# A change to a kernel

A Trainium2 kernel in raw Bass. Each change is traced through the code before it is run; then its result is given, and at the end why.

## The inputs

The reference program's inputs, by name, type and shape:

~~~text
x: float32 [8, 256, 128]
ctx_768: float32 [8, 256, 96]
L0_xattn_W_Q: float32 [128, 128]
L0_xattn_W_K: float32 [96, 128]
L0_xattn_W_V: float32 [96, 128]
L0_xattn_W_O: float32 [128, 128]
L0_xattn_ln_lat_g: float32 [128]
L0_xattn_ln_lat_b: float32 [128]
L0_xattn_ln_in_g: float32 [96]
L0_xattn_ln_in_b: float32 [96]
L0_ffn_W_r: float32 [128, 128]
L0_ffn_W_k: float32 [128, 128]
L0_ffn_W_v: float32 [128, 128]
L0_ffn_mu_r: float32 [128]
L0_ffn_mu_k: float32 [128]
L1_xattn_Wq: float32 [128, 128]
L1_xattn_bq: float32 [128]
L1_xattn_Wk: float32 [96, 128]
L1_xattn_bk: float32 [128]
L1_xattn_Wv: float32 [96, 128]
L1_xattn_bv: float32 [128]
L1_xattn_W1: float32 [128, 256]
L1_xattn_b1: float32 [256]
L1_xattn_W2: float32 [256, 128]
L1_xattn_b2: float32 [128]
L1_ffn_router_w: float32 [8, 128]
L1_ffn_w_gate: float32 [8, 256, 128]
L1_ffn_w_up: float32 [8, 256, 128]
L1_ffn_w_down: float32 [8, 128, 256]
L2_xattn_Wq: float32 [128, 128]
L2_xattn_bq: float32 [128]
L2_xattn_Wk: float32 [96, 128]
L2_xattn_bk: float32 [128]
L2_xattn_Wv: float32 [96, 128]
L2_xattn_bv: float32 [128]
L2_xattn_Wo: float32 [128, 128]
L2_xattn_bo: float32 [128]
L2_ffn_ln_g: float32 [128]
L2_ffn_ln_b: float32 [128]
L2_ffn_rW: float32 [128, 8]
L2_ffn_rb: float32 [8]
L2_ffn_W1: float32 [8, 128, 256]
L2_ffn_b1: float32 [8, 256]
L2_ffn_W2: float32 [8, 256, 128]
L2_ffn_b2: float32 [8, 128]
L3_xattn_ln1_g: float32 [128]
L3_xattn_ln1_b: float32 [128]
L3_xattn_ln2_g: float32 [96]
L3_xattn_ln2_b: float32 [96]
L3_xattn_Wq: float32 [128, 128]
L3_xattn_bq: float32 [128]
L3_xattn_Wk: float32 [96, 128]
L3_xattn_bk: float32 [128]
L3_xattn_Wv: float32 [96, 128]
L3_xattn_bv: float32 [128]
L3_xattn_Wo: float32 [128, 128]
L3_xattn_bo: float32 [128]
L3_ffn_gate_w: float32 [8, 128]
L3_ffn_w1: float32 [8, 128, 128]
L3_ffn_w2: float32 [8, 128, 128]
L3_ffn_w3: float32 [8, 128, 128]
L3_ffn_w1s: float32 [1, 128, 128]
L3_ffn_w2s: float32 [1, 128, 128]
L3_ffn_w3s: float32 [1, 128, 128]
~~~

## The kernel

This version passes the check below. Parts that the changes do not touch are left out, as marked.

~~~python
from contextlib import ExitStack
import math
import concourse.bass as bass
from concourse import mybir
import numpy as np
F32 = mybir.dt.float32
BF16 = mybir.dt.bfloat16
I32 = mybir.dt.int32
ALU = mybir.AluOpType
ACT = mybir.ActivationFunctionType
AX = mybir.AxisListType.X
P = 128
B = 8
T = 256
D = 128
C = 96
NT = B * T // P
EPS = 1e-5
NBLK = 4
BLK = B * T // NBLK
BT = BLK // P
# ... lines 22 to 30 left out
PACKS = {
    "consts": [("ident", 128), ("index", 8), ("upper", 128), ("iota", 128), ("earlier", 64), ("fulls", 8)],
# ... lines 33 to 39 left out
    "att3": [("wq", 128), ("wk", 128), ("wv", 128), ("bq", 1), ("bk", 1), ("bv", 128), ("wo", 128), ("bo", 128),
# ... lines 41 to 49 left out
SORTED = ("moe1", "moe3")
EXPERT = {"moe1": 768, "moe3": 384}
PART = {"moe1": (range(0, 8), range(8, NT)), "moe3": (range(0, 6), range(6, 12), range(12, NT))}
NORMED = {"moe1": (range(0, 8), range(8, 14), range(14, NT)), "moe3": PART["moe3"]}
# ... lines 54 to 57 left out
TILES = {s: tuple(part_tiles(tiles) for tiles in PART[s]) for s in SORTED}
PART_AT = {s: tuple(sum(TILES[s][:g]) for g in range(len(PART[s]))) for s in SORTED}
ALL_TILES = {s: sum(TILES[s]) for s in SORTED}
MOST_TILES = max(ALL_TILES.values())
MOST_TOKENS = max(len(tiles) for s in SORTED for tiles in PART[s])
# ... lines 63 to 65 left out
SORT_STEPS = {"stats": ((-1, 3), (2, 3)), "rstd": ((-1, 4), (2, 4)), "norm": ((-1, 8), (2, 6)), "logits": (-1, 15),
              "top": (0, 1), "exp": (0, 2), "first": (0, 4), "second": (0, 6), "mark": (0, 8), "rank": (0, 9),
              "place": (0, 11), "weigh": (1, 12), "load": (2, 6)}
TURN_STEPS = ((-1, 10), (-1, 12), (2, 13), (2, 15))
TURNED_STEPS = ((-1, 11), (-1, 13), (3, 0), (3, 1))
SEND_FROM = 14
ZERO_STEPS = range(-14, -2)
# ... lines 73 to 84 stand in the diff
IN_FLIGHT = 3
REGISTERS = 3
SEND_TILE = 5
FETCH_TILE = 25
ROW_BEATS = {8: [1, 2, 3, 4, 4, 5, 5, 6], 16: [1 + u for u in range(16)]}
# ... lines 90 to 99 left out
MIX_BEATS = {"stats": (5, 5), "rstd": (6, 6), "norm": (7, 10), "turn": (3, 5), "turned": (4, 6), "rk": (6, 10), "gate": (7, 11),
             "gated": (5, 6), "mixed": (6, 7)}
CHAIN = ("turn", "finish", "turn_o", "ot", "proj", "hid", "proj2", "residual")
CHAIN_BEATS = {8: (1, 2, 4, 5, 6, None, None, 7), 16: (1, 2, 4, 5, 6, 7, 9, 10)}
H = HEADS
PER_BATCH = {s: (1, 8) for s in ATT}
PER_MIX = {"ffn0": (1, 8)}
ALL_ATT = {s: (1, 8) for s in (*ATT, "att3")}
AT_ONCE = ("moe1", "moe2", "att3", "moe3")
GROUPS = {s: PART[s] if s in SORTED else (range(0, NT - BT), range(NT - BT, NT)) for s in ("moe1", "moe2", "att3", "moe3")}
# ... lines 110 to 112 left out
PER_PART = {s: (len(PART[s]), 1) for s in SORTED}
CHUNKED = {s: (len(CHUNKS[s]), 1) for s in SORTED}
EVENTS = {
# ... lines 116 to 120 left out
    "zt_psum": {**PER_BATCH, **{s: (4, 1) for s in AT_ONCE}, **CHUNKED, "att3": (8, 1)},
    "zt_ready": {**PER_BATCH, **{s: (4, 1) for s in AT_ONCE}, **CHUNKED, "att3": (8, 1)},
    "x_plus": {"moe2": (2, 1)},
    "x_updated": {**ALL_ATT, "moe2": (8, 4), "moe3": (1, 4)},
    "joined": {s: (NT, 1) for s in SORTED},
# ... lines 126 to 133 left out
    "xb_ready": {s: (1, 8) for s in ("att1", "att2", "att3")},
# ... lines 135 to 164 left out
    "s_psum": {"att3": (1, 8)},
    "smax_ready": {"att3": (1, 8)},
    "nbias_ready": {"att3": (1, 8)},
    "p_ready": {"att3": (1, 8)},
    "rden_ready": {"att3": (1, 8)},
    "pt_psum": {"att3": (1, 8)},
    "pt_ready": {"att3": (1, 8)},
    "pv_psum": {"att3": (1, 8)},
    "logits_psum": {s: (len(GROUPS[s]), 1) for s in MOE},
    "route_steps": {s: (n, 1) for s, n in ROUTE_STEPS.items()},
    "route_exp_in": {s: (len(GROUPS[s]), 1) for s in MOE},
    "route_exp": {s: (len(GROUPS[s]), 1) for s in MOE},
# ... lines 177 to 221 left out
def build(nc, args, out):
    counts = Counts()
    done = counts.done
    with ExitStack() as ctx:
# ... lines 226 to 299 left out
        shared_gate, shared_h = (stack[2][:, :, :, :].rearrange("p h a t -> p (h a t)").bitcast(F32)
# ... lines 301 to 312 left out
        place = sb("place", [P, 2, MOST_TOKENS])
# ... lines 314 to 336 left out
        gathered = [nc.dram_tensor(f"gathered_{g}", (TILES["moe1"][g] * P, D), F32, kind="Internal").ap() for g in range(2)]
        averaged = {(s, g): nc.dram_tensor(f"outputs_{s}_{g}", (TILES[s][g] * P, D), F32, kind="Internal").ap()
                    for s in SORTED for g in range(len(PART[s]))}
# ... lines 340 to 348 left out
        def max_chain(link):
            return lambda s: [row_beats(s)[-1] + MAX_CHAIN[H[s]]["split turn copy".split().index(link)]]
        def head_number(s, a, u):
            return B * sum(H[t] for t in ATT[:ATT.index(s)]) + a * H[s] + u
# ... lines 353 to 358 left out
        def buf(s, b):
            return (B * ATT.index(s) + b) % 3
# ... lines 361 to 375 left out
        def due(flow, step, u, role, beats):
            tail, total = step[0], B * len(FLOWS[flow])
            lag, at = "pmad".index(role), 0
# ... lines 379 to 391 left out
        def chain(link):
            def beats(s):
                k = CHAIN_BEATS[H[s]][CHAIN.index(link)]
# ... lines 395 to 421 left out
        def turn_event(s, i):
            return 4 if s == "att3" and i == 3 else i
        def context_event(i):
            return 4 + i if i else 3
# ... lines 426 to 432 stand in the diff
            n = B * ATT.index(s) + b - back
            return (ATT[n // B], n % B) if n >= 0 else None
        def valid(b):
            return 0 <= b < B
        def wait(eng, name, stage, b, k=None):
            value = done(name, stage, b, k)
            if isinstance(value, int) and value <= 0:
                return
            eng.wait_ge(sem[name], value)
        def before(stage):
            names = [s for s in STAGES if s != "ffn0"]
            return names[names.index(stage) - 1] if names.index(stage) else None
        def after(stage):
            return STAGES[STAGES.index(stage) + 1]
        def wait_x(eng, stage):
            prev = before(stage)
            if prev:
                eng.wait_ge(sem["x_updated"], done("x_updated", prev, 99))
        def uses(s, b):
            return [st for st in ATT for i in range(B)
                    if buf(st, i) == buf(s, b) and (ATT.index(st), i) <= (ATT.index(s), b)]
# ... lines 454 to 459 left out
        def part_of(s, j):
            return [g for g in range(len(PART[s])) if j >= PART_AT[s][g]][-1]
        def table_of(s, g):
            return gathered[g % 2]
        def serial(s, j):
            return sum(ALL_TILES[t] for t in SORTED[:SORTED.index(s)]) + j
        def ring(s, j, n):
            return serial(s, j) % n, 16 * (serial(s, j) // n + 1)
        def loads_of(s):
            heads, j = [], 0
            while j < ALL_TILES[s]:
                alone = j + 1 in (*PART_AT[s], ALL_TILES[s]) or serial(s, j) % AHEAD == AHEAD - 1
# ... lines 472 to 474 left out
        def arrival(s, j):
            head = [h for h, _ in loads_of(s) if h <= j][-1]
            i = serial(s, head) % AHEAD
            same = [h for t in SORTED[:SORTED.index(s) + 1] for h, _ in loads_of(t)
                    if serial(t, h) % AHEAD == i and serial(t, h) <= serial(s, head)]
            return i, 16 * len(same)
        def sending(s, t, k):
            n = (SORTED.index(s) * NT + t) * 2 + k
            return n % IN_FLIGHT, 16 * (n // IN_FLIGHT + 1)
        def sends_of(s, t, i):
            return 16 * len(range(i, (SORTED.index(s) * NT + t) * 2, IN_FLIGHT))
        def fetched(s, t, k):
            n = (SORTED.index(s) * NT + t) * 2 + k
            return n % BACK, 16 * (n // BACK + 1)
        def wait_outputs(eng, s, g):
            for j in range(PART_AT[s][g] + TILES[s][g] - KEPT, PART_AT[s][g] + TILES[s][g]):
# ... lines 491 to 498 left out
        def _(sp):
# ... lines 500 to 510 left out
            for s in ("moe1", "att2", "att3"):
                sp.dma_start(pack[s][:, 0:cols[s]], args[s]).then_inc(loaded[s], 16)
            def load_tile(s, j):
                g, (i, landed) = part_of(s, j), ring(s, j, AHEAD)
                if j == PART_AT[s][g]:
# ... lines 516 to 520 left out
                if j + n > AHEAD:
                    wait(sp, "taken_psum", s, 0, j + n - 1 - AHEAD)
                at = (j - PART_AT[s][g]) * P
# ... lines 524 to 580 left out
            sp.wait_ge(sem["x_updated"], done("x_updated", "moe2", 99))
            sp.dma_start(pack["moe3"][:, 0:cols["moe3"]], args["moe3"]).then_inc(loaded["moe3"], 16)
            pass_tiles("moe3")
            for blk in range(NBLK):
                wait(sp, "x_updated", "moe3", blk)
                wait(sp, "joined", "moe3", 0, (blk + 1) * BT - 1)
                sp.dma_start(out.rearrange("(n p) d -> p n d", p=P)[:, blk * BT:(blk + 1) * BT, :],
                             x_sb[:, blk * BT:(blk + 1) * BT, :]).then_inc(stored, 16)
            sp.wait_ge(stored, 16 * NBLK)
        @block.vector
        def _(dve):
# ... lines 592 to 599 left out
            def take_stats(s, n, context):
# ... lines 601 to 603 left out
                if s == "att2":
                    wait(dve, "joined", before(s), 0, 2 * n + 1)
# ... lines 606 to 631 left out
            def stats_all(s, g, tiles):
                if tiles[-1] == NT - 1:
                    wait_x(dve, s)
                elif before(s) in MOE:
                    wait(dve, "x_updated", before(s), tiles[-1] // BT, E - 1)
                else:
                    wait(dve, "x_updated", before(s), tiles[-1] // 2)
# ... lines 639 to 648 left out
            def apply_all(s, g, tiles):
                wait(dve, "moments_ready", s, 0, g)
                wait(dve, "rstd_ready", s, 0, g)
                wait(dve, "zt_psum", before(s), 99)
                for t in tiles:
                    last = dve.tensor_scalar(z[:, t, :], x_sb[:, t, :], moments[:, t, 0:1], rstd[:, 0, t:t + 1],
                                             ALU.subtract, ALU.mult)
                    if t in [chunk[-1] for chunk in chunks_of(s)]:
                        last.then_inc(sem["z_ready"], 1)
            def plus_norm(s, g):
                tiles = GROUPS[s][g]
                wait(dve, "zt_psum", s, 0, tiles[-1] // BT)
# ... lines 661 to 676 left out
            def residual(s, d):
# ... lines 678 to 682 left out
                dve.tensor_tensor(x_sb[:, 2 * d:2 * d + 2, :],
                                  ps[:, ND, 2 * D:4 * D].rearrange("p (t c) -> p t c", t=2), base, ALU.add)\
                    .then_inc(sem["x_updated"], 1)
# ... lines 686 to 788 left out
            def mix_take_stats(f):
                s = "ffn0"
                wait(dve, "x_updated", "att0", f)
# ... lines 792 to 817 left out
            def batch_stats(b, last_of=None):
                wait(dve, "x_updated", "att3", b)
# ... lines 820 to 824 left out
            def single_head():
# ... lines 826 to 829 left out
                for step in range(B + 2):
# ... lines 831 to 865 left out
                    if valid(d):
                        wait(dve, "proj_psum", s, d)
                        wait(dve, "xb_ready", s, d)
                        dve.tensor_tensor(x_sb[:, 2 * d:2 * d + 2, :], ps[:, 6, 0:2 * D].rearrange("p (t c) -> p t c", t=2),
                                          xb[:, :, :], ALU.add).then_inc(sem["x_updated"], 1)
# ... lines 871 to 895 left out
            def route_logits(s, g):
                chain, over, idx, lgg, rtg, rsg, wg = router_of(s, g)
                lp = logits_at(s, GROUPS[s][g]).rearrange("p (n e) -> p n e", e=E)
                wait(dve, "logits_psum", s, 0, g)
                if s == "moe2":
                    rb = par(s, "rb").unsqueeze(1).to_broadcast([P, len(GROUPS[s][g]), E])
                    chain(dve.tensor_tensor(lgg, lp, rb, ALU.add))
                else:
                    chain(dve.tensor_copy(lgg, lp))
                chain(dve.tensor_reduce(rsg[0], lgg, AX, ALU.max))
                dve.tensor_tensor(rtg[0], lgg, over(rsg[0]), ALU.subtract).then_inc(sem["route_exp_in"], 1)
            def route_pick(s, g, rounds=(0, 1), piece=None):
                chain, over, idx, e_all, rtg, rsg, wg = router_of(s, g)
                for r in rounds:
                    src = e_all if r == 0 else rtg[0]
                    if piece != 1:
                        if r == 0:
                            wait(dve, "route_exp", s, 0, g)
                            chain(dve.tensor_reduce(rsg[0], e_all, AX, ALU.add))
                            chain(dve.reciprocal(rsg[3], rsg[0]))
                        chain(dve.tensor_reduce(rsg[1], src, AX, ALU.max))
                        chain(dve.tensor_tensor(rtg[1], src, over(rsg[1]), ALU.is_equal))
                    if piece != 0:
                        chain(dve.tensor_tensor(rtg[1], rtg[1], idx, ALU.mult))
                        chain(dve.tensor_reduce(rsg[2], rtg[1], AX, ALU.min))
                        chain(dve.tensor_tensor(rtg[2 - r], over(rsg[2]), idx, ALU.is_equal))
                        if r == 0:
                            chain(dve.scalar_tensor_tensor(out=rtg[0], in0=rtg[2], scalar=-2.0, in1=e_all,
                                                           op0=ALU.mult, op1=ALU.add))
            def route_weights(s, g):
                chain, over, idx, e_all, rtg, rsg, wg = router_of(s, g)
                chain(dve.tensor_tensor(rtg[2], rtg[2], rtg[1], ALU.add))
                chain(dve.tensor_tensor(rtg[2], rtg[2], e_all, ALU.mult))
                if s == "moe3":
                    dve.tensor_tensor(wg, rtg[2], over(rsg[3]), ALU.mult).then_inc(sem["weights_ready"], 1)
                else:
                    chain(dve.tensor_tensor(rtg[2], rtg[2], over(rsg[3]), ALU.mult))
                    chain(dve.tensor_reduce(rsg[0], rtg[2], AX, ALU.add))
                    if s == "moe2":
                        chain(dve.tensor_scalar(rsg[0], rsg[0], 1e-8, None, ALU.max))
                    chain(dve.reciprocal(rsg[1], rsg[0]))
                    dve.tensor_tensor(wg, rtg[2], over(rsg[1]), ALU.mult).then_inc(sem["weights_ready"], 1)
                assert s in SORTED or steps_taken[s] == (g + 1) * ROUTE_STEPS[s] // 2
                assert s in SORTED or steps_taken["moe1"] == ROUTE_STEPS["moe1"], steps_taken
                wait(dve, "weights_ready", s, 0, g)
            def mark_picks(s, g):
                chain, over, idx, e_all, rtg, rsg, wg = router_of(s, g)
                if g:
                    wait(dve, "ranks_psum", s, 0, g - 1)
                n = len(GROUPS[s][g])
                dve.tensor_copy(picks[:, 0, 0:n, :], rtg[2])
                dve.tensor_tensor(picks16[:, 0:n, :], rtg[2], rtg[1], ALU.add).then_inc(sem["picked"], 1)
                chain(dve.tensor_copy(picks[:, 1, 0:n, :], rtg[1]))
            def place_tokens(s, g, part):
                chain, over, idx, e_all, rtg, rsg, wg = router_of(s, g)
                tiles, at = GROUPS[s][g], lists_of(s)
                n, ts = len(tiles), slice(tiles[0], tiles[-1] + 1)
# ... lines 953 to 956 left out
                ends = flat(at, 2048 + 320, TILES[s][g], E)
                ended = flat(at, 2048 + 560, TILES[s][g])
                if part == 0:
# ... lines 960 to 968 left out
                if part == 1:
# ... lines 970 to 972 left out
                    chain(dve.tensor_reduce(place[:, :, 0:n], each, AX, ALU.add))
                    dve.tensor_copy(placed[:, :, ts], place[:, :, 0:n]).then_inc(sem["placed_ready"], 1)
                if part == 2:
                    chain(dve.tensor_tensor(each, picked, wg.unsqueeze(1).to_broadcast([P, 2, n, E]), ALU.mult))
                    chain(dve.tensor_reduce(share[:, :, ts], each, AX, ALU.add))
                if part == 3:
                    chain(dve.tensor_tensor(full[:, 2, :], full[:, 0, :], full[:, 1, :], ALU.add))
                    chain(dve.tensor_tensor(ends, full[:, 2, :].unsqueeze(1).to_broadcast([P, TILES[s][g], E]),
                                            par("consts", "iota")[:, 0:TILES[s][g]].unsqueeze(2).to_broadcast([P, TILES[s][g], E]),
                                            ALU.is_le))
                    chain(dve.tensor_reduce(ended, ends, AX, ALU.add))
                    dve.tensor_scalar(expert_at[:, PART_AT[s][g]:PART_AT[s][g] + TILES[s][g]], ended, float(E - 1), float(EXPERT[s]),
                                      ALU.min, ALU.mult).then_inc(sem["experts_ready"], 1)
            def scale_rows(s, g):
                tiles = GROUPS[s][g]
                ts = slice(tiles[0], tiles[-1] + 1)
                for k in range(2):
                    last = dve.tensor_tensor(rows_of[:, k, ts, :], z[:, ts, :],
                                             share[:, k, ts].unsqueeze(2).to_broadcast([P, len(tiles), D]), ALU.mult)
                last.then_inc(sem["rows_scaled"], 1)
            def join_outputs(s, t):
                for k in range(2):
# ... lines 995 to 1001 stand in the diff
                        last = dve.scalar_tensor_tensor(out=x_sb[:, t, :], in0=back[:, n, :], scalar=share[:, k, t:t + 1],
                                                        in1=x_sb[:, t, :], op0=ALU.mult, op1=ALU.add)
                    if k == 0:
                        router_of(s, 0)[0](last)
                last.then_inc(sem["joined"], 1)
            def beside_tile(s, j):
                at = SORT_BEATS
                if j == at["top"]:
                    route_logits(s, 1)
                if j in at["first"]:
                    route_pick(s, 1, (0,), at["first"].index(j))
                if j == at["second"][0]:
                    route_pick(s, 1, (1,))
                if j == at["mark"]:
                    mark_picks(s, 1)
                if j == at["weigh"]:
                    route_weights(s, 1)
                if j in at["place"]:
                    place_tokens(s, 1, at["place"].index(j))
                if j == at["place"][2]:
                    place_tokens(s, 1, 3)
                if j in JOIN_TILES:
                    join_outputs(s, JOIN_TILES.index(j))
# ... lines 1025 to 1069 stand in the diff
                assert steps_taken[s] == ROUTE_STEPS[s], steps_taken
            def multiply_shared(s, blk):
                wait(dve, "shared_gate", s, blk)
                dve.tensor_tensor(shared_h[:, blk, :], ps[:, shared_banks(blk)[1], :], shared_gate[:, blk, :], ALU.mult)\
# ... lines 1074 to 1079 stand in the diff
            def beside_last_tiles(e):
                first = EARLY[0]
                if e == 0:
                    dve.wait_ge(loaded[first], 16)
                    take_stats(first, 0, False)
# ... lines 1085 to 1088 left out
            def sorted_tiles(s):
                tiles, w = ALL_TILES[s], EXPERT[s] // 3
                for j in range(-2, tiles + 1):
                    if 0 <= j + 1 < tiles:
                        i = (j + 1) % 2
                        dve.wait_ge(sem["gate_done"], done("gate_done", s, 0, j + 1))
                        dve.wait_ge(sem["ht_psum"], done("ht_psum", s, 0, j - 1)) if j >= 1 else None
                        dve.tensor_tensor(hidden[:, i, 0:w], ps[:, i, w:2 * w], gate_of[:, i, 0:w], ALU.mult)\
                            .then_inc(sem["h_ready"], 1)
                    if 0 <= j - 1:
                        i, landed = ring(s, j - 1, KEPT)
                        dve.wait_ge(sem["y_psum"], done("y_psum", s, 0, j - 1))
                        if landed > 16:
                            dve.wait_ge(y_out[i], landed - 16)
                        dve.tensor_copy(y_kept[:, i, :], ps[:, 4, 0:D]).then_inc(sem["y_ready"], 1)
                    beside_tile(s, j) if s == "moe1" else beside_late_tile(s, j)
            def add_bias_of_block(i):
                s = "moe2"
                wait(dve, "bias_psum", s, 0, i)
                wait(dve, "x_updated", s, 0, i + 2)
                xs = x_sb[:, i * BT:(i + 1) * BT, :]
                dve.tensor_tensor(xs, xs, ps[:, 6, :].rearrange("p (t c) -> p t c", t=BT), ALU.add)\
                    .then_inc(sem["bias_added"], 1)
                wait(dve, "bias_added", s, 0, i)
            def beside_first_block(s, e):
                if e == 1:
                    plus_norm(s, 1)
                    route_logits(s, 1)
                if e == 3:
                    route_pick(s, 1)
                if e == 4:
                    route_weights(s, 1)
                if s == "moe2" and e >= 4:
                    add_bias_of_block(e - 4)
            def add_y(s, blk, e):
                wait(dve, "y_psum", s, blk, e)
                wait(dve, "x_updated", s, blk, e - 1)
                for t in range(BT):
                    xt = x_sb[:, bass.ds(blk * BT + t, 1), :].rearrange("p a d -> p (a d)")
                    w = weights[:, bass.ds(blk * BT + t, 1), e:e + 1].rearrange("p a d -> p (a d)")
                    last = dve.scalar_tensor_tensor(out=xt, in0=ps[:, 4 + e % 2, t * D:(t + 1) * D],
                                                    scalar=w, in1=xt, op0=ALU.mult, op1=ALU.add)
                last.then_inc(sem["x_updated"], 1)
            def block_of(s, blk, first=False, final=False):
                for e in range(E):
                    if first and e == 0:
                        route_logits(s, 0)
                        route_pick(s, 0)
                        route_weights(s, 0)
# ... lines 1138 to 1143 left out
                    if final and s == "moe2" and e == 1:
                        stats_all("att3", 0, GROUPS["att3"][0])
                    if final and s == "moe2" and e == 3:
                        apply_all("att3", 0, GROUPS["att3"][0])
            def experts(s):
                dve.wait_ge(loaded[s], 16)
                if s == "moe1":
                    stats_all(s, len(NORMED[s]) - 1, NORMED[s][-1])
                    apply_all(s, len(NORMED[s]) - 1, NORMED[s][-1])
                    sorted_tiles(s)
# ... lines 1154 to 1158 left out
                apply_all(s, 1, GROUPS[s][1])
                plus_norm(s, 0)
                block_of(s, 0, True)
                with dve.Fori(1, NBLK - 1) as blk:
                    block_of(s, blk)
                block_of(s, NBLK - 1, final=True)
                add_y(s, NBLK - 1, E - 1)
            for s in STAGES:
# ... lines 1167 to 1170 left out
                elif s == "att3":
# ... lines 1172 to 1175 left out
        def _(pool):
            pool.wait_ge(const_ready, 1)
            def make_rstd_all(s, g, tiles):
                wait(pool, "moments_ready", s, 0, g)
                wait(pool, "z_ready", before(s), 99)
                wait(pool, "x_plus", "moe2", 99) if s == "att3" else None
# ... lines 1182 to 1205 left out
            def add_bias(s, d):
                wait(pool, "mixed", "ffn0", 99) if s == "att1" and d == B - 1 else None
                wait(pool, "x_updated", s, d - 1)
                wait(pool, "joined", "moe1", 0, 2 * d + 1) if s == "att2" else None
# ... lines 1210 to 1296 left out
            def send_row(s, g, t, k):
# ... lines 1298 to 1300 left out
                    pool.wait_ge(zeros_out, 16 * ZEROINGS) if s == SORTED[0] and g == 0 else None
                    wait(pool, "placed_ready", s, 0, g)
                if landed > 16:
                    pool.wait_ge(sent[i], landed - 16)
                if s == "moe3":
                    if n == 0:
                        wait(pool, "rows_scaled", s, 0, g)
                    if g:
                        wait(pool, "taken_psum", s, 0, max(LATE_SENDS[g] + n, (TILES[s][0] - 1) * (g - 1)))
                elif g:
                    wait(pool, "taken_psum", s, 0, SEND_TILE + n)
                else:
                    done_heads = SEND_FROM + 2 * n - COL_BEAT[16]
                    wait(pool, "cols_psum", "att" + s[3:], B - 2 + done_heads // 16, done_heads % 16)
                at = bass.IndirectOffsetOnAxis(ap=placed[:, k, t:t + 1], axis=0)
                row = rows_of[:, k, t, :] if s == "moe3" else z[:, t, :]
                pool.indirect_dma_start(table_of(s, g), at, row, None).then_inc(sent[i], 16)
            def fetch_output(s, t, k):
                g = [t in tiles for tiles in GROUPS[s]].index(True)
# ... lines 1320 to 1322 left out
                if landed > 16:
                    at = 2 * (t - BACK // 2) + k
                    wait(pool, "joined", s, 0, at // 2)
# ... lines 1326 to 1329 left out
                if s == "moe3" and LATE_FETCHES[g] is not None:
                    at = LATE_FETCHES[g] + 2 * (t - GROUPS[s][g][0]) + k
                    wait(pool, "taken_psum", s, 0, min(at, ALL_TILES[s] - 1))
                if s == "moe1" and t < 2 * FETCHED_EARLY:
                    wait(pool, "taken_psum", s, 0, min(FETCH_TILE + 2 * t + k, ALL_TILES[s] - 1))
                at = bass.IndirectOffsetOnAxis(ap=placed[:, k, t:t + 1], axis=0)
                pool.indirect_dma_start(back[:, n, :], None, averaged[s, g], at).then_inc(back_in[n], 16)
            def sorted_tiles(s):
                make_rstd_all(s, len(NORMED[s]) - 1, NORMED[s][-1])
                for t in GROUPS[s][1]:
                    for k in range(2):
                        send_row(s, 1, t, k)
                for t in range(2 * FETCHED_EARLY):
                    for k in range(2):
                        fetch_output(s, t, k)
                    if t == 5:
                        make_rstd(EARLY[0], 0, False)
            def late_parts(s):
# ... lines 1348 to 1350 left out
                make_rstd_all(s, 2, PART[s][2])
# ... lines 1352 to 1358 left out
            for s in STAGES:
# ... lines 1360 to 1364 left out
                if s == "moe1":
                    sorted_tiles(s)
# ... lines 1367 to 1370 left out
                else:
                    make_rstd_all(s, 0, GROUPS[s][0])
                    make_rstd_all(s, 1, GROUPS[s][1])
                    for d in range(B):
                        if d == B // 2:
                            make_rstd_all("moe3", 0, PART["moe3"][0])
                        if d == B - 1:
                            make_rstd_all("moe3", 1, PART["moe3"][1])
                        add_bias(s, d)
        @block.scalar
        def _(act):
            act.wait_ge(const_ready, 1)
            def copy_turned(s, p):
# ... lines 1384 to 1386 left out
                if s == "att0":
                    wait(act, "v_psum", s, p - 1)
                    nc.scalar.activation(dst, ps[:, TURN, 0:T], ACT.Identity, bias=par(s, "xb"), scale=par(s, "xg"))
                    last = nc.scalar.activation(ct[:, 0, :], ps[0:C, TURN, T:2 * T], ACT.Identity, bias=par(s, "cb", C),
                                                scale=par(s, "cg", C))
# ... lines 1392 to 1394 left out
            def copy_all(s, chunks=range(4)):
                if chunks[0] == 0:
                    act.wait_ge(loaded[s], 16)
                for i in chunks:
                    wait(act, "zt_psum", s, 0, turn_event(s, i))
                    if s in MOE:
                        wait(act, "qk_psum", before(s), chunks_of(s)[i][-1] // 2 if s == "moe3" else 99)
                    chunk = chunks_of(s)[i]
                    dst = zt[:, chunk[0] // 2:chunk[-1] // 2 + 1, 1:1 + T]
                    src = ps[:, turn_bank(s, i), 0:len(chunk) * P].rearrange("p (b t) -> p b t", t=T)
                    if s in ("moe2", "att3"):
                        last = nc.scalar.activation(dst, src, ACT.Identity, bias=par(s, "xb"), scale=par(s, "xg"))
                    else:
                        last = nc.scalar.activation(dst, src, ACT.Copy)
                    last.then_inc(sem["zt_ready"], 1)
# ... lines 1410 to 1413 left out
            def fill_ones(i):
                ones = stack[i][MAXROW:MAXROW + 3, :, 1, :].bitcast(F32)
                half = neghalf[MAXROW:MAXROW + 3, 0, 0:1].unsqueeze(2).to_broadcast([3, 16, T // 2])
                nc.scalar.activation(ones, half, ACT.Copy, scale=-2.0 * TWO_ONES).then_inc(maxrow_ones, 1)
            def beat(flow, step, u):
# ... lines 1419 to 1435 left out
                if u == mix_at("turned", heads) and f2 is not None:
                    wait(act, "val_psum", "ffn0", f2)
                    wait(act, "gated", "ffn0", f2 - 1)
                    nc.scalar.activation(val, ps[:, TURN, T:2 * T], ACT.Copy, scale=0.5).then_inc(sem["val_ready"], 1)
# ... lines 1440 to 1446 left out
                for st, b, h in due(flow, step, u, "a", column_beats):
                    i = slot(st, b, h)
                    scale = float(D // H[st]) ** -0.5
# ... lines 1450 to 1502 left out
            def copy_max(s, m):
                wait(act, "maxt_psum", s, m)
                if (s, m) != ("att0", 0):
                    prev_s, prev_b = (s, m - 1) if m else (ATT[ATT.index(s) - 1], B - 1)
# ... lines 1507 to 1510 left out
            def route_exp(s, g):
                ts = slice(GROUPS[s][g][0], GROUPS[s][g][-1] + 1)
                wait(act, "route_exp_in", s, 0, g)
                nc.scalar.activation(lg[:, ts, :], rt[0][:, ts, :], ACT.Exp).then_inc(sem["route_exp"], 1)
# ... lines 1515 to 1518 left out
            def beside_first_block(s, e):
                if e == 0:
                    route_exp(s, 0)
                    copy_all(s, range(3, 4))
                if e == 2:
                    route_exp(s, 1)
                if 3 <= e < 3 + NBLK:
                    copy_weights(s, e - 3)
            def single_head():
                s = "att3"
                scale = float(D) ** -0.5
                for step in range(B + 2):
                    p, m, d = step, step - 1, step - 2
                    if valid(p):
                        if p % 2 == 0:
                            wait(act, "zt_psum", s, 0, context_event(p // 2))
                            wait(act, "v_psum", s, p - 1)
                            nc.scalar.activation(ct[:, :, :], ps[0:C, 7, :].rearrange("p (b t) -> p b t", b=2),
                                                 ACT.Identity, bias=par(s, "cb", C), scale=par(s, "cg", C))\
# ... lines 1538 to 1547 left out
                    if valid(m):
                        wait(act, "smax_ready", s, m)
                        nc.scalar.activation(nbias[:, :], negmax[:, :, 0:1].rearrange("p t h -> p (t h)"), ACT.Copy,
                                             scale=scale).then_inc(sem["nbias_ready"], 1)
                        wait(act, "nbias_ready", s, m)
                        wait(act, "pt_psum", s, m - 1)
                        for t in range(2):
                            last = nc.scalar.activation(prob[:, t, :], ps[:, 2, t * T:(t + 1) * T], ACT.Exp,
                                                        bias=nbias[:, t:t + 1], scale=scale,
                                                        accum_out=den3[:, m % 2, t:t + 1])
                        last.then_inc(sem["p_ready"], 1)
                    if step == 6:
                        copy_all("moe3", range(2))
                    if step == 9:
                        copy_all("moe3", range(2, 4))
# ... lines 1563 to 1566 left out
                    if step == 0:
                        copy_all(s, range(3, 4))
                    if step == 6:
                        route_exp("moe3", 0)
# ... lines 1571 to 1579 left out
            def sorted_tiles(s):
                tiles, w = ALL_TILES[s], EXPERT[s] // 3
                for j in range(-2, tiles):
                    if 0 <= j + 2 < tiles:
                        act.wait_ge(sem["taken_psum"], done("taken_psum", s, 0, j + 2))
                        act.wait_ge(sem["up_psum"], done("up_psum", s, 0, j)) if j >= 0 else None
                        nc.scalar.activation(taken_t[:, j % 2, :], ps[:, 2, 0:P], ACT.Copy).then_inc(sem["taken_ready"], 1)
                    if 0 <= j + 1 < tiles:
                        i = (j + 1) % 2
                        act.wait_ge(sem["up_psum"], done("up_psum", s, 0, j + 1))
                        act.wait_ge(sem["h_ready"], done("h_ready", s, 0, j - 1)) if j >= 1 else None
                        nc.scalar.activation(gate_of[:, i, 0:w], ps[:, i, 0:w], ACT.Silu).then_inc(sem["gate_done"], 1)
                    if 0 <= j:
                        act.wait_ge(sem["ht_psum"], done("ht_psum", s, 0, j))
# ... lines 1594 to 1601 stand in the diff
                    if j == SORT_BEATS["exp"]:
                        route_exp(s, 1)
                    if j in EARLY_TILES:
                        beside_last_tiles(EARLY_TILES.index(j))
            def late_parts(s):
                for blk in range(SHARED_EARLY):
# ... lines 1608 to 1614 stand in the diff
                    .then_inc(sem["shared_gate"], 1)
            def block_of(s, blk, first=False, final=False):
                for e in range(E):
                    for c in range(2):
                        k = 2 * e + c
# ... lines 1620 to 1625 left out
                    if final and s == "moe2" and 5 <= e < 8:
                        copy_all("att3", range(e - 5, e - 4))
            def experts(s):
                block_of(s, 0, True)
                with act.Fori(1, NBLK - 1) as blk:
                    block_of(s, blk)
                block_of(s, NBLK - 1, final=True)
            for s in STAGES:
# ... lines 1634 to 1638 left out
                if s == "att3":
                    single_head()
                elif s == "moe1":
                    sorted_tiles(s)
# ... lines 1643 to 1647 left out
        def _(pe):
            pe.wait_ge(const_ready, 1)
            def turn(s, p):
# ... lines 1651 to 1657 left out
            def turn_all(s, chunks=range(4)):
                for i in chunks:
                    wait(pe, "z_ready", s, 0, i)
                    if i == 2 and s not in SORTED:
                        wait(pe, "zt_ready", s, 0, 0)
                    if s == "moe1" and i == 1:
                        wait(pe, "zt_ready", s, 0, 0)
                    if s == "moe3" and i in (1, 3):
                        wait(pe, "zt_ready", s, 0, i - 1)
                    for k, t in enumerate(chunks_of(s)[i]):
                        last = pe.transpose(ps[:, turn_bank(s, i), k * P:(k + 1) * P], z[:, t, :], ident)
                    last.then_inc(sem["zt_psum"], 1)
            def logits(s, g):
                pe.wait_ge(loaded[s], 16)
                wait(pe, "zt_ready", s, 0, last_chunk(s, g))
                for t in GROUPS[s][g]:
                    last = pe.matmul(logits_at(s, [t]), zt[:, t // 2, 1 + (t % 2) * P:1 + (t % 2 + 1) * P],
                                     par(s, "router"), start=True, stop=True)
                last.then_inc(sem["logits_psum"], 1)
            def turn_weights(s, i):
                wait(pe, "weights_ready", s, 0, 0 if i < NBLK - 1 else 1)
                if i and wt_bank(s, i) == wt_bank(s, i - 1):
                    wait(pe, "wt_ready", s, 0, i - 1)
                for t in range(BT):
                    last = pe.transpose(ps[0:E, wt_bank(s, i), t * P:(t + 1) * P], weights[:, i * BT + t, :], ident)
                last.then_inc(sem["wt_psum"], 1)
            def biases(s, i):
                wait(pe, "wt_ready", s, 0, i)
                wait(pe, "bias_added", s, 0, i - 1) if i else wait(pe, "zt_ready", s, 0)
                for t in range(BT):
                    last = pe.matmul(ps[:, 6, t * D:(t + 1) * D], wt[:, (i * BT + t) * P:(i * BT + t + 1) * P],
                                     par(s, "b2", E), start=True, stop=True)
                last.then_inc(sem["bias_psum"], 1)
            def beside_first_block(s, e):
                if e == 0:
                    logits(s, 0)
                    turn_all(s, range(3, 4))
                if e == 1:
                    logits(s, 1)
                if 3 <= e < 3 + NBLK:
# ... lines 1698 to 1757 left out
            def turn_averages(s, d):
                wait(pe, "nd_ready", s, d)
                wait(pe, "x_updated", s, d - 1) if d or before(s) not in SORTED else None
# ... lines 1761 to 1887 left out
            def single_head():
# ... lines 1889 to 1895 left out
                for step in range(B + 2):
# ... lines 1897 to 1940 left out
                    if step == 8:
                        rank_tokens("moe3", 0)
                    if valid(d):
                        wait(pe, "ot_ready", s, d - 1)
                        turn_o(s, d, 5)
                        wait(pe, "x_updated", s, d - 1)
                        project_o(s, d, 6)
                    if step == 0:
                        turn_all(s, range(3, 4))
                    if step == 6:
                        logits("moe3", 0)
                    if step == 9:
                        wait(pe, "placed_ready", "moe3", 0, 0)
                        logits("moe3", 1)
            def down(s, blk, e):
# ... lines 1956 to 1960 left out
                wait(pe, "x_updated", s, blk, e - 2)
                for t in range(BT):
# ... lines 1963 to 1968 left out
            def beside_last_tiles(e):
                first = EARLY[0]
                if e == 2:
                    pe.wait_ge(loaded[first], 16)
                    turn(first, 0)
                for u in EARLY_BEATS[e]:
                    beat(first, next(steps_of(first)), u)
                if e == E - 1:
                    wait(pe, "qk_ready", first, 0)
                    turn(first, 1)
            def rank_tokens(s, g):
                n = len(GROUPS[s][g])
                wait(pe, "picked", s, 0, g)
                ranks = ranks_at(s, g)
                pe.matmul(ranks[:, 0:n, :], upper16[:, :], picks16[:, 0:n, :], start=True, stop=False, skip_group_check=True)
                for back_by in range(1, n + 1):
                    last = pe.matmul(ranks[:, back_by:n + 1, :], ones16[:, :], picks16[:, 0:n + 1 - back_by, :], start=False,
                                     stop=(back_by == n), skip_group_check=True)
                last.then_inc(sem["ranks_psum"], 1)
            weights_at = {}
            def load_experts(s, tiles):
                g = part_of(s, tiles.start)
                if tiles.start == PART_AT[s][g]:
                    pe.wait_ge(sem["experts_ready"], done("experts_ready", s, 0, g))
                found = nc.values_load_multi_w_load_instructions(
                    expert_at[0:1, tiles], [mybir.EngineType.PE], min_val=0, max_val=(E - 1) * EXPERT[s],
                    skip_runtime_bounds_check_because="the program takes the smaller of it and the last expert")[1]
                weights_at.update(zip(range(tiles.start, tiles.stop), found))
            def sorted_tiles(s):
                tiles, w = ALL_TILES[s], EXPERT[s] // 3
                for j in range(-2, tiles + 2):
                    if 0 <= j + 2 < tiles:
# ... lines 2001 to 2004 left out
                        pe.transpose(ps[:, 2, 0:P], taken[:, i, :], ident).then_inc(sem["taken_psum"], 1)
                    if 0 <= j + 1 < tiles:
# ... lines 2007 to 2011 left out
                        if j + 1 + REGISTERS < tiles:
                            load_experts(s, slice(j + 1 + REGISTERS, j + 2 + REGISTERS))
# ... lines 2014 to 2019 left out
                    if 0 <= j - 1 < tiles:
                        pe.wait_ge(sem["ht_ready"], done("ht_ready", s, 0, j - 1))
                        pe.wait_ge(sem["y_ready"], done("y_ready", s, 0, j - 2)) if j >= 2 else None
                        at = weights_at[j - 1]
                        for c in range(w // P):
                            last = pe.matmul(ps[:, 4, 0:D], turned[:, (j - 1) % 2, c * P:(c + 1) * P],
                                             par(s, "experts")[:, bass.ds(at + (2 * w + c * D), D)], start=(c == 0),
# ... lines 2027 to 2035 stand in the diff
                    if j == SORT_BEATS["logits"]:
                        logits(s, 1)
                    if j == SORT_BEATS["rank"]:
                        rank_tokens(s, 1)
# ... lines 2040 to 2061 stand in the diff
                rhs = zt[:, 2 * blk:2 * blk + 2, 1:1 + T]
                pe.matmul(ps[:, shared_banks(blk)[0], :], w1, rhs, start=True, stop=True)
                pe.matmul(ps[:, shared_banks(blk)[1], :], w3, rhs, start=True, stop=True).then_inc(sem["shared_psum"], 1)
            def close_shared(s, blk):
                wait(pe, "shared_h", s, blk)
                for t in range(BT):
                    last = pe.matmul(ps[:, shared_banks(blk)[2], t * D:(t + 1) * D], shared_h[:, blk, t * P:(t + 1) * P],
                                     par(s, "shared")[:, 2 * P:3 * P], start=True, stop=True)
                last.then_inc(sem["shared_y"], 1)
            def block_of(s, blk, first=False, final=False):
                for e in range(E):
# ... lines 2073 to 2085 left out
                    if final and s == "moe2" and 4 <= e < 7:
                        turn_all("att3", range(e - 4, e - 3))
            def experts(s):
                block_of(s, 0, True)
                with pe.Fori(1, NBLK - 1) as blk:
                    block_of(s, blk)
                block_of(s, NBLK - 1, final=True)
                down(s, NBLK - 1, E - 1)
            for s in STAGES:
# ... lines 2095 to 2103 left out
                elif s == "att3":
                    single_head()
                elif s == "moe1":
                    sorted_tiles(s)
# ... lines 2108 to 2111 left out
def columns(inputs):
    f = {k: np.asarray(a) for k, a in inputs.items()}
# ... lines 2114 to 2134 left out
    got["consts"] = {"ident": np.eye(P, dtype=np.float32), "index": row(np.arange(E, dtype=np.float32) - E),
# ... lines 2136 to 2167 left out
    for s, names in PACKS.items():
        a = np.zeros((P, sum(w for _, w in names)), np.float32)
        at = 0
        for name, w in names:
            part = got[s][name]
# ... lines 2173 to 2190 left out
~~~

## The check

Each version is built for the chip and then run in the instruction-level simulator with its race detector on. The run must end, and the outputs must be finite and agree with the reference within bounds. A version can fail by a data race, a semaphore race, a deadlock, NaN or inf, wrong values, a read of memory that it has not written, or a refusal by the build. The simulator fills memory that was never written with NaN and refuses most reads of bytes that still belong to an earlier tile.

## Change 1, to the kernel above

~~~diff
--- before.py
+++ after.py
@@ -73,12 +73,13 @@
 ZEROINGS = len(ZERO_STEPS) + 1
 SORT_BEATS = {"turn": -1, "logits": 0, "top": 1, "exp": 1, "first": (2, 3), "second": (4, 4), "mark": 5, "rank": 5,
               "place": (6, 7, 9), "weigh": 8}
-LATE_BEATS = {"turn": 1, "logits": 2, "top": 3, "exp": 3, "first": (4, 5), "second": (6, 7), "mark": 8, "rank": 8,
-              "place": (10, 11), "weigh": 12, "scale": 13, "load": 14}
-SHARED_EARLY = 3
-LATE_JOINS = {28: 0, 30: 1, 32: 2, 34: 3, 36: 4, 38: 5, 47: 6, 49: 7, 51: 8}
-LATE_SENDS = (None, 2, 15)
-LATE_FETCHES = (23, 42, None)
+LATE_BEATS = {1: {"first": (0, 1), "second": (2, 3), "mark": 4, "rank": 4, "weigh": 5, "place": (6, 7), "scale": 8, "load": 9},
+              2: {"norm": 9, "turn": 10, "logits": 11, "top": 12, "exp": 12, "first": (13, 14), "second": (15, 16), "mark": 17,
+                  "rank": 17, "weigh": 18, "place": (19, 20), "scale": 21, "load": 22}}
+LATE_JOINS = {34: 0, 36: 1, 38: 2, 40: 3, 42: 4, 44: 5, 47: 6, 49: 7, 51: 8}
+LATE_SENDS = (None, 10, 23)
+LATE_FETCHES = (28, 42, None)
+SHARED_EARLY = 2
 EARLY_TILES = (33, 34, 36, 37, 39, 41, 43, 45)
 JOIN_TILES = (30, 31, 33, 34, 35, 37, 39, 40)
 FETCHED_EARLY = 4
@@ -426,7 +427,7 @@
         def wt_bank(s, i):
             return SIDE
         def shared_banks(blk):
-            return (0, 1, 6) if blk == 1 else (2, 3, 4)
+            return (0, 1, 6) if blk % 2 else (2, 3, 4)
         def mix_at(what, heads):
             return MIX_BEATS[what][heads == 16]
         def batch_before(s, b, back):
@@ -995,7 +996,7 @@
                     n, landed = fetched(s, t, k)
                     dve.wait_ge(back_in[n], landed)
                     if s == "moe3" and k == 0:
-                        wait(dve, "x_updated", s, t // BT)
+                        wait(dve, "x_updated", s, t // BT) if t // BT < SHARED_EARLY or t >= len(LATE_JOINS) else None
                     if s == "moe3":
                         last = dve.tensor_tensor(x_sb[:, t, :], back[:, n, :], x_sb[:, t, :], ALU.add)
                     else:
@@ -1025,45 +1026,39 @@
                 if j in EARLY_TILES:
                     beside_last_tiles(EARLY_TILES.index(j))
             def beside_late_tile(s, j):
-                at, g = LATE_BEATS, len(PART[s]) - 1
-                if j == at["top"]:
-                    route_logits(s, g)
-                if j in at["first"]:
-                    route_pick(s, g, (0,), at["first"].index(j))
-                if j in at["second"]:
-                    route_pick(s, g, (1,), at["second"].index(j))
-                if j == at["mark"]:
-                    mark_picks(s, g)
-                if j in at["place"]:
-                    place_tokens(s, g, at["place"].index(j))
-                if j == at["weigh"]:
-                    route_weights(s, g)
-                if j == at["scale"]:
-                    place_tokens(s, g, 2)
-                    scale_rows(s, g)
-                if j == at["load"]:
-                    place_tokens(s, g, 3)
+                for g, at in LATE_BEATS.items():
+                    if j == at.get("norm"):
+                        apply_all(s, g, PART[s][g])
+                    if j == at.get("top"):
+                        route_logits(s, g)
+                    if j in at["first"]:
+                        route_pick(s, g, (0,), at["first"].index(j))
+                    if j in at["second"]:
+                        route_pick(s, g, (1,), at["second"].index(j))
+                    if j == at["mark"]:
+                        mark_picks(s, g)
+                    if j == at["weigh"]:
+                        route_weights(s, g)
+                    if j in at["place"]:
+                        place_tokens(s, g, at["place"].index(j))
+                    if j == at["scale"]:
+                        place_tokens(s, g, 2)
+                        scale_rows(s, g)
+                    if j == at["load"]:
+                        place_tokens(s, g, 3)
                 if j in LATE_JOINS:
                     join_outputs(s, LATE_JOINS[j])
             def late_parts(s):
                 batch_stats(B - 1, 2)
                 multiply_shared(s, 0)
+                multiply_shared(s, 1)
                 route_logits(s, 1)
-                multiply_shared(s, 1)
                 add_shared(s, 0)
-                route_pick(s, 1)
-                mark_picks(s, 1)
+                add_shared(s, 1)
+                sorted_tiles(s)
                 multiply_shared(s, 2)
-                add_shared(s, 1)
-                route_weights(s, 1)
-                for part in range(3):
-                    place_tokens(s, 1, part)
-                scale_rows(s, 1)
+                multiply_shared(s, 3)
                 add_shared(s, 2)
-                place_tokens(s, 1, 3)
-                apply_all(s, 2, PART[s][2])
-                sorted_tiles(s)
-                multiply_shared(s, 3)
                 add_shared(s, 3)
                 for t in range(len(LATE_JOINS), NT):
                     join_outputs(s, t)
@@ -1074,6 +1069,8 @@
                     .then_inc(sem["shared_h"], 1)
             def add_shared(s, blk):
                 wait(dve, "shared_y", s, blk)
+                early = min((blk + 1) * BT, len(LATE_JOINS)) - 1
+                wait(dve, "joined", s, 0, early) if blk >= SHARED_EARLY and early >= blk * BT else None
                 xs = x_sb[:, blk * BT:(blk + 1) * BT, :]
                 dve.tensor_tensor(xs, xs, ps[:, shared_banks(blk)[2], :].rearrange("p (t c) -> p t c", t=BT), ALU.add)\
                     .then_inc(sem["x_updated"], 1)
@@ -1594,8 +1591,8 @@
                         act.wait_ge(sem["y_psum"], done("y_psum", s, 0, j - 2)) if j >= 2 else None
                         nc.scalar.activation(turned[:, j % 2, 0:w], ps[:, 3, 0:w], ACT.Copy).then_inc(sem["ht_ready"], 1)
                     if s == "moe3":
-                        copy_all(s, range(4, 5)) if j == LATE_BEATS["turn"] else None
-                        route_exp(s, len(PART[s]) - 1) if j == LATE_BEATS["exp"] else None
+                        copy_all(s, range(4, 5)) if j == LATE_BEATS[2]["turn"] else None
+                        route_exp(s, 2) if j == LATE_BEATS[2]["exp"] else None
                         continue
                     if j == SORT_BEATS["turn"]:
                         copy_all(s, [len(CHUNKS[s]) - 1])
@@ -1608,7 +1605,8 @@
                     silu_shared(s, blk)
                     route_exp(s, 1) if blk == 0 else None
                 sorted_tiles(s)
-                silu_shared(s, 3)
+                for blk in range(SHARED_EARLY, NBLK):
+                    silu_shared(s, blk)
             def silu_shared(s, blk):
                 wait(act, "shared_psum", s, blk)
                 nc.scalar.activation(shared_gate[:, blk, :], ps[:, shared_banks(blk)[0], :], ACT.Silu)\
@@ -2027,9 +2025,10 @@
                                              stop=(c == w // P - 1))
                         last.then_inc(sem["y_psum"], 1)
                     if s == "moe3":
-                        turn_all(s, range(4, 5)) if j == LATE_BEATS["turn"] else None
-                        logits(s, len(PART[s]) - 1) if j == LATE_BEATS["logits"] else None
-                        rank_tokens(s, len(PART[s]) - 1) if j == LATE_BEATS["rank"] else None
+                        turn_all(s, range(4, 5)) if j == LATE_BEATS[2]["turn"] else None
+                        logits(s, 2) if j == LATE_BEATS[2]["logits"] else None
+                        for g in LATE_BEATS:
+                            rank_tokens(s, g) if j == LATE_BEATS[g]["rank"] else None
                         continue
                     if j == SORT_BEATS["turn"]:
                         turn_all(s, [len(CHUNKS[s]) - 1])
@@ -2040,22 +2039,18 @@
                     if j in EARLY_TILES:
                         beside_last_tiles(EARLY_TILES.index(j))
             def late_parts(s):
-                for blk in range(SHARED_EARLY):
-                    if blk == 1:
-                        wait(pe, "x_updated", "att3", B - 1)
-                    if blk == 2:
-                        wait(pe, "shared_h", s, 0)
-                    open_shared(s, blk)
-                    if blk:
-                        close_shared(s, blk - 1)
-                rank_tokens(s, 1)
+                open_shared(s, 0)
+                wait(pe, "x_updated", "att3", B - 1)
+                open_shared(s, 1)
+                close_shared(s, 0)
+                close_shared(s, 1)
+                load_experts(s, slice(0, REGISTERS))
                 wait(pe, "x_updated", s, 0)
-                close_shared(s, 2)
-                load_experts(s, slice(0, REGISTERS))
-                wait(pe, "x_updated", s, 2)
                 sorted_tiles(s)
                 wait(pe, "y_ready", s, 0)
+                open_shared(s, 2)
                 open_shared(s, 3)
+                close_shared(s, 2)
                 close_shared(s, 3)
             def open_shared(s, blk):
                 w1, w3 = (par(s, "shared")[:, i * P:(i + 1) * P] for i in range(2))
~~~

### Trace

1. The diff, hunk by hunk.
- Constants: `LATE_BEATS` becomes one table per part. `LATE_SENDS` goes from (None, 2, 15) to (None, 10, 23), `LATE_FETCHES` from (23, 42, None) to (28, 42, None), and `SHARED_EARLY` from 3 to 2. `LATE_JOINS` starts at beat 34.
- `shared_banks`: block 3 moves to banks (0, 1, 6).
- `join_outputs`: the `x_updated` wait becomes conditional.
- Vector `beside_late_tile` and `late_parts`: routing of part 1 and `apply_all` of part 2 move into the tile loop; block 2 of the shared expert moves after it.
- `add_shared`: gains a `joined` wait.
- Scalar: `copy_all` and `route_exp` of part 2 go to beats 10 and 12; silu of blocks 2 and 3 comes after the loop.
- Tensor: `rank_tokens` for both parts is in the loop; the opens and closes are rearranged and the `x_updated` 2 wait is removed.

2. Early shared blocks. Is a bank overwritten before its reader is done? Block 0 uses banks 2, 3, 4 and block 1 uses 0, 1, 6, the latter opened after `wait(pe, "x_updated", "att3", B - 1)`. `close_shared(1)` waits for `shared_h` 1, so gate and product reads of banks 0 and 1 are over, and in-order counting covers block 0. `wait(pe, "x_updated", s, 0)` covers bank 4 before `y` is written there. The tile loop may start safely on banks 0 to 4.

3. Bank 6 is still read by `add_shared(s, 1)` when the loop starts. `ranks_at`, `logits_at` and `turn_bank` are left out. The first added PSUM writer is `rank_tokens(s, 1)` at beat 4, which waits for `picked`. `mark_picks` raises that on Vector at beat 4, behind `add_shared(1)` in the Vector queue, which the Trainium skill calls strict FIFO. Part 2's turning at beat 10 waits for `z_ready`, raised at beat 9 on the same queue. The removed wait has a substitute.

4. Late shared blocks. After the loop, `wait(pe, "y_ready", s, 0)` frees bank 4. Banks 0 to 3 were read before the final `h_ready`, `taken_ready` and `ht_ready`. Tensor opens 2 and 3, then closes 2 and 3; Scalar runs silu 2, 3; Vector multiplies 2, 3, then adds 2, 3. Each wait has its producer earlier. Block 3's `zt` comes from chunk 4, and `logits(s, 2)` already waited for that copy.

5. Joins against adds. Is x_sb tile 8 updated by two Vector instructions with no wait? Tile 8 joins at beat 51 without `x_updated`, since 8 // 4 = 2 and 8 < 9. `add_shared(2)` has early = min(12, 9) - 1 = 8, and waits for `joined` 8. Block 3 has early = 8 < 12, so no wait, and none of its tiles is joined yet. Tiles 9 to 15 join later and wait for `x_updated`. Correct order, and addition does not care which came first.

6. Beats of part 2. At beat 9 Vector runs `apply_all`; x_sb tiles 12 to 15 are untouched by joins up to tile 8 and by `add_shared` 0 and 1. At 10 Tensor turns and Scalar copies; at 11 Tensor's `logits` waits for that copy; at 12 Vector reads them and Scalar takes the exponent. Vector at 12 waits for `gate_done` 13, which Scalar issues in beat 12 ahead of `route_exp`. No cycle there. `mark_picks(2)` at 17 waits for `ranks_psum` 1, issued at 4.

7. Sizes for the sends. `part_tiles` is left out. `EARLY_TILES` ends at 45, and Scalar's loop `range(-2, tiles)` must reach it to emit the last piece, so `moe1` needs at least 46 tiles. Two parts of eight token tiles each make 16 full tiles of picks, and up to seven more for partial experts: 23 + 23 = 46, an agreement. By the same rule `moe3` has 12 + 7 = 19, 19, and 8 + 7 = 15, so `PART_AT` is 0, 19, 38 and the total 53, which leaves room for the join at 51.

8. Sends of part 1. The line is `wait(pool, "taken_psum", s, 0, max(LATE_SENDS[g] + n, (TILES[s][0] - 1) * (g - 1)))`. For g = 1 the second term is 0. There are 6 token tiles times 2 picks, 12 sends. The definition of `n` in `send_row` is left out. Is it per send or per token tile?
The old numbers suit per send: 2 to 13 for part 1, then 15 to 22 for part 2, then fetches at 23. The new ones keep the spacing: 10 to 21, then 23. `if n == 0:` also guards a wait needed once. For `moe1`, 5 + 15 = 20 stays under its 23.

9. Follow the per-send reading. The last send of part 1, n = 11, waits until tile 21 has been taken. Tiles 19, 20 and 21 are already part 1's own rows. SP's `load_tile` has `if j == PART_AT[s][g]:` at j = 19; its body is left out, but `sends_of` beside it counts all sends up to a tile, and the gathered table is only complete once all twelve have landed. So SP at tile 19 waits for sends 9, 10 and 11; send 9 waits for `taken_psum` of tile 19; Tensor's transpose of tile 19 waits for SP's load. That is a cycle: Pool, SP and Tensor stop. With the old 2, the last wait was tile 13, under 19.

10. Were `n` per token tile, the last wait would be tile 15, under 19, and no cycle would arise. For part 2, 23 + 7 = 30 is under 38 either way.

11. Fetches of part 0 wait for 28 + 2t + k, up to 39. Tile 39 belongs to part 2, whose sends must precede. If Pool issued these fetches before the sends of part 2, they would block too; the old maximum was 34. The order in Pool's `late_parts` is left out; the old numbers (sends to 22, fetches from 23) suggest sends first, which is harmless. Joins: tile 0 needs fetches at 28 and 29 and joins at 34; tile 5 needs 39 and joins at 44. Those are satisfied.

12. Weighing. Bank reuse, counts and x_sb order hold. The riskiest place is the send gate of part 1: 10 + 11 = 21 against a part that ends at tile 18. Under the reading the constants favour, it is a cycle on every schedule. The definition of `n` is unseen, so some chance of a pass remains. The forecast is a hang, with Pool at the last sends of part 1 and SP at tile 19.

Verdict before the run: it deadlocks (chance of passing: 32 in 100).

### Result

The version deadlocked.

~~~text
DeadlockException: Deadlock detected!
simulate(): machine quiescent with 39 timeline(s) still parked — deadlock:
  core 0 I-13901: parked on SemWait { wait: SyncWait { sync_type: semaphore, id: 185, ant_name: Some("shared_h"), wait_mode: sem_ge_imm, wait_value: Some(2), wait_reg: None }, receive_overhead_ns: 29 }
  core 0 I-3650: parked on SemWait { wait: SyncWait { sync_type: semaphore, id: 184, ant_name: Some("shared_gate"), wait_mode: sem_ge_imm, wait_value: Some(2), wait_reg: None }, receive_overhead_ns: 7 }
[cut]
~~~

## Trying a fix

I-13901, parked on shared_h at 2, fits Tensor in close_shared(s, 1); I-3650, on shared_gate at 2, fits Vector in multiply_shared(s, 1). Scalar's silu of block 0 gives gate 1, then route_exp(s, 1) runs before silu of block 1 and needs route_exp_in from route_logits(s, 1). The change put that behind multiply_shared(s, 1), closing Vector-Scalar and stopping Tensor. Vector needs its old order. Moving Scalar's exponent instead would leave the logits read after bank 6 may be rewritten; their bank is unseen. The cycle of step 9 likely lies behind this one: if n counts sends, 10 + 11 = 21 passes part 1's first tile, likely 19. A base of 7 ends at 18, and rows_scaled still holds the first send.

~~~diff
--- before.py
+++ after.py
@@ -78,5 +78,5 @@
                   "rank": 17, "weigh": 18, "place": (19, 20), "scale": 21, "load": 22}}
 LATE_JOINS = {34: 0, 36: 1, 38: 2, 40: 3, 42: 4, 44: 5, 47: 6, 49: 7, 51: 8}
-LATE_SENDS = (None, 10, 23)
+LATE_SENDS = (None, 7, 23)
 LATE_FETCHES = (28, 42, None)
 SHARED_EARLY = 2
@@ -1052,6 +1052,6 @@
                 batch_stats(B - 1, 2)
                 multiply_shared(s, 0)
+                route_logits(s, 1)
                 multiply_shared(s, 1)
-                route_logits(s, 1)
                 add_shared(s, 0)
                 add_shared(s, 1)
~~~

Vector raises route_exp_in before it needs gate 2, so Scalar can leave route_exp, finish silu 1 and free both reported waits. The last send of part 1 waits for tile 18 at most, before the table is needed. The lower base removes only pacing. Risk remains in the unseen bank choices, the tile counts and Pool's order of sends and fetches, where part 0's fetches now reach tile 39. A pass is somewhat more likely than not. Chance of passing: 66 in 100.

The patched version passed the check.

The run confirms the two hunks together, not on a chip; the exchange in Vector's `late_parts` cures the reported cycle. It takes back one reordering: `multiply_shared(s, 1)` no longer precedes `route_logits(s, 1)`. Moving Scalar's `route_exp(s, 1)` behind both silus was another place; the objection about "bank 6" guessed at left-out lines. So did the base of 7: no run shows that 10 deadlocks, or that a lower base "removes only pacing".

## Why change 1 failed

The rule is from the code: on each engine a later instruction cannot pass an earlier wait, so two crossed waits never end. Before the change `route_logits(s, 1)` needed only the first gate. A chip would hang too: the Trainium skill's page on debugging hangs lists an unsatisfiable set of semaphore waits as a cause, and its PSUM page makes the Scalar and Vector queues strict FIFO.

The trace in hindsight. The outcome was reached by a wrong cause: step 9's send gate. The machine stops earlier, and part 1's sends never start, since `if n == 0:` waits for `rows_scaled`, raised inside the tile loop. Step 2's "The tile loop may start safely on banks 0 to 4" holds for banks only: it does not follow the waits. Step 1's "routing of part 1" moving into the tile loop is false for its first step: `LATE_BEATS[1]` has no `"top"`, and `route_logits(s, 1)` stays in `late_parts`. Step 8's old gates "15 to 22 for part 2" leave out the second term of the `max`, which is 18 if `TILES[s][0]` is 19, so under the per-send reading they ran from 18 to 22. Step 12's "The riskiest place is the send gate of part 1" is false, as the cycle ahead of the loop is certain and the gate's is not.

Steps 7 to 9 rest on unprinted `part_tiles`, `n` and the body of `load_tile`. The patched version lowers the base of that gate to 7, so its pass leaves open whether the cycle of step 9 existed.

To carry over. When instructions are exchanged on one engine's queue, list the semaphore each waits for and raises, and look at the order in which the queues of the other engines produce and consume those semaphores; a circle of waits, through two engines or more, is a deadlock.
